# Prologue PSUM sharing, split mask preparation, a direct tail of the softmax denominator, and reordered steps around the half boundaries and the kernel's end

A Trainium2 kernel in Tile, reviewed for correctness before it was run.

## The reference

~~~python
import numpy as np
import jax
import jax.numpy as jnp
def _softmax(x, axis=-1):
    return jax.nn.softmax(x, axis=axis)
def _gelu(x):
    return jax.nn.gelu(x, approximate=True)
def _silu(x):
    return jax.nn.silu(x)
def _sigmoid(x):
    return jax.nn.sigmoid(x)
def _layernorm(x, axis=-1, eps=1e-05):
    m = jnp.mean(x, axis=axis, keepdims=True)
    v = jnp.var(x, axis=axis, keepdims=True)
    return (x - m) / jnp.sqrt(v + eps)
def _scatter_add(tgt, idx, src, axis=0):
    return tgt.at[idx].add(src)
def _segment_sum(src, seg, n):
    return jax.ops.segment_sum(src, seg, n)
kernel_name = 'mk_adaln_ffn_d1_seqx_r2_d1fd78'
def setup_inputs(seed: int=0):
    np.random.seed(seed)
    _w = jnp.asarray
    def _rec_inputs():
        import jax
        import jax.numpy as jnp
        _rk = jax.random.key(seed)
        x = 7.22e-05 + 1 * jax.random.normal(jax.random.fold_in(_rk, 1), (8, 512, 1024), jnp.float32)
        _lenS = 512 - jax.random.randint(jax.random.fold_in(_rk, 7), (8,), 0, max(1, 512 // 4) + 1, jnp.int32)
        _lenS2 = 512 - jax.random.randint(jax.random.fold_in(_rk, 8), (8,), 0, max(1, 512 // 4) + 1, jnp.int32)
        cond_2048 = jax.random.bernoulli(jax.random.fold_in(_rk, 11), 0.8975, (8, 1024)).astype(jnp.float32)
        return (x, cond_2048)
    x, cond_2048 = _rec_inputs()
    def _L0_cond_setup():
        import jax, jax.numpy as jnp
        import numpy as np
        import math
        D_MODEL = 512
        NUM_HEAD = 16
        NEG_INF = -1e+30
        key = jax.random.key(seed)
        k_x, k_m, k_q, k_k, k_v = jax.random.split(key, 5)
        B, C, T = (4, D_MODEL, 1024)
        x = jax.random.normal(k_x, (B, C, T), dtype=jnp.float32)
        mask = (jax.random.uniform(k_m, (B, T)) < 0.9).astype(jnp.float32)
        limit = math.sqrt(6.0 / (C + C))
        Wq = jax.random.uniform(k_q, (C, C), minval=-limit, maxval=limit, dtype=jnp.float32)
        Wk = jax.random.uniform(k_k, (C, C), minval=-limit, maxval=limit, dtype=jnp.float32)
        Wv = jax.random.uniform(k_v, (C, C), minval=-limit, maxval=limit, dtype=jnp.float32)
        b = jnp.zeros((1,), dtype=jnp.float32)
        return {'x': x, 'mask': mask, 'Wq': Wq, 'Wk': Wk, 'Wv': Wv, 'b': b}
    _L0_cond_all = _L0_cond_setup()
    _L0_cond_in = {k: v for k, v in _L0_cond_all.items() if k in ('Wq', 'Wk', 'Wv', 'b')}
    del _L0_cond_all
    def _L0_ffn_setup():
        import jax, jax.numpy as jnp
        import numpy as np
        EPS = 1e-07
        def per_token_quant_int8(x, eps=EPS):
            absmax = jnp.max(jnp.abs(x), axis=-1, keepdims=True)
            scale = jnp.maximum(absmax, eps) / 127.0
            q = jnp.clip(jnp.round(x / scale), -128, 127).astype(jnp.int8)
            return (q, scale)
        key = jax.random.key(seed)
        k1, k2, k3, k4 = jax.random.split(key, 4)
        B, S, IN, OUT = (4, 2048, 1024, 1024)
        x = jax.random.normal(k1, (B, S, IN), dtype=jnp.float32)
        weight = jax.random.randint(k2, (OUT, IN), -127, 128, dtype=jnp.int32).astype(jnp.int8)
        w_scale = jax.random.uniform(k3, (OUT, 1), dtype=jnp.float32) * 0.01 + 0.0001
        bias = jax.random.normal(k4, (OUT,), dtype=jnp.float32)
        return {'x': x, 'weight': weight, 'w_scale': w_scale, 'bias': bias}
    _L0_ffn_all = _L0_ffn_setup()
    _L0_ffn_in = {k: v for k, v in _L0_ffn_all.items() if k in ('weight', 'w_scale', 'bias')}
    del _L0_ffn_all
    return {'x': x, 'cond_2048': cond_2048, 'L0_cond_Wq': _L0_cond_in['Wq'], 'L0_cond_Wk': _L0_cond_in['Wk'], 'L0_cond_Wv': _L0_cond_in['Wv'], 'L0_cond_b': _L0_cond_in['b'], 'L0_ffn_weight': _L0_ffn_in['weight'], 'L0_ffn_w_scale': _L0_ffn_in['w_scale'], 'L0_ffn_bias': _L0_ffn_in['bias']}
def reference(x, cond_2048, L0_cond_Wq, L0_cond_Wk, L0_cond_Wv, L0_cond_b, L0_ffn_weight, L0_ffn_w_scale, L0_ffn_bias):
    import jax
    import jax.numpy as jnp
    def _L0_cond_ref(x, mask, Wq, Wk, Wv, b):
        import jax, jax.numpy as jnp
        import numpy as np
        import math
        D_MODEL = 512
        NUM_HEAD = 16
        NEG_INF = -1e+30
        B, C, T = x.shape
        H = NUM_HEAD
        Dh = C // H
        def proj(W):
            y = jnp.einsum('oc,bct->bto', W, x)
            return y.reshape(B, T, H, Dh).transpose(0, 2, 1, 3)
        Q, K, V = (proj(Wq), proj(Wk), proj(Wv))
        att = jnp.einsum('bhqd,bhkd->bhqk', Q, K) * (1.0 / math.sqrt(Dh))
        att = att + b[0]
        m = mask[:, None, None, :]
        att = att * m + (1.0 - m) * NEG_INF
        att = jax.nn.softmax(att, axis=-1)
        y = jnp.einsum('bhqk,bhkd->bhqd', att, V)
        y = y.transpose(0, 2, 1, 3).reshape(B, T, C)
        return y.transpose(0, 2, 1)
    def _L0_ffn_ref(x, weight, w_scale, bias):
        import jax, jax.numpy as jnp
        import numpy as np
        EPS = 1e-07
        def per_token_quant_int8(x, eps=EPS):
            absmax = jnp.max(jnp.abs(x), axis=-1, keepdims=True)
            scale = jnp.maximum(absmax, eps) / 127.0
            q = jnp.clip(jnp.round(x / scale), -128, 127).astype(jnp.int8)
            return (q, scale)
        q, in_scale = per_token_quant_int8(x)
        acc = jnp.einsum('bsk,nk->bsn', q, weight, preferred_element_type=jnp.int32)
        out = acc.astype(jnp.float32) * in_scale * w_scale[:, 0] + bias
        return out.astype(jnp.float16)
    x = x + _L0_ffn_ref(_L0_cond_ref(x, cond_2048, L0_cond_Wq, L0_cond_Wk, L0_cond_Wv, L0_cond_b), L0_ffn_weight, L0_ffn_w_scale, L0_ffn_bias)
    return x
_drawn_inputs = setup_inputs
def setup_inputs(seed=0):
    import zlib
    import numpy as np
    out = dict(_drawn_inputs(seed))
    spreads = {}
    factors = {}
    for name, (base, spread) in spreads.items():
        noise = np.random.default_rng([zlib.crc32(name.encode()), seed]).standard_normal(out[name].shape)
        drawn = base * np.exp(spread * noise) if base else spread * noise
        out[name] = jnp.asarray(drawn.astype(out[name].dtype))
    for name, factor in factors.items():
        out[name] = (out[name] * factor).astype(out[name].dtype)
    return out
~~~

## The kernel before

This version passed the check below.

~~~python
import math
from contextlib import ExitStack
import concourse.bass as bass
import concourse.tile as tile
from concourse import mybir
from concourse.masks import make_identity
from concourse._compat import with_exitstack
F32 = mybir.dt.float32
F16 = mybir.dt.float16
BF = mybir.dt.bfloat16
I8 = mybir.dt.int8
I32 = mybir.dt.int32
F32R = mybir.dt.float32r
AF = mybir.ActivationFunctionType
ALU = mybir.AluOpType
AX = mybir.AxisListType
PSUM = bass.MemoryType.PSUM
P = 128
DH = 32
HG = P // DH
HALF = 512
NEG = 1e30
HIGH = 3.0e38
ROUND = 12582912.0
EPS = 1e-7
@with_exitstack
def kernel_body(
    ctx: ExitStack,
    tc: tile.TileContext,
    x: bass.AP,
    cond: bass.AP,
    condT: bass.AP,
    wqT: bass.AP,
    wkT: bass.AP,
    wvT: bass.AP,
    att_b: bass.AP,
    w8T: bass.AP,
    w_scale: bass.AP,
    bias: bass.AP,
    out: bass.AP,
):
    nc = tc.nc
    B, C, T = x.shape
    N = out.shape[2]
    NG = C // P
    NT = T // P
    NH = T // HALF
    HN = HALF // P
    n_groups = B * NG
    n_halves = n_groups * NH
    n_steps = n_halves * NT
    SG = NH * NT
    UH = HG * HN
    SCALE = 1.0 / math.sqrt(DH)
    const = ctx.enter_context(tc.tile_pool(name="const", bufs=1))
    xpool = ctx.enter_context(tc.tile_pool(name="x", bufs=5))
    mpool = ctx.enter_context(tc.tile_pool(name="mask", bufs=2))
    qkpool = ctx.enter_context(tc.tile_pool(name="qk", bufs=2))
    stack = ctx.enter_context(tc.tile_pool(name="stack", bufs=4))
    epool = ctx.enter_context(tc.tile_pool(name="e", bufs=3))
    small = ctx.enter_context(tc.tile_pool(name="small", bufs=2))
    work = ctx.enter_context(tc.tile_pool(name="work", bufs=1))
    ps_s = ctx.enter_context(tc.tile_pool(name="ps_s", bufs=2, space=PSUM))
    ps_m = ctx.enter_context(tc.tile_pool(name="ps_m", bufs=1, space=PSUM))
    ps_av = ctx.enter_context(tc.tile_pool(name="ps_av", bufs=1, space=PSUM))
    ps_job = ctx.enter_context(tc.tile_pool(name="ps_job", bufs=1, space=PSUM))
    def bank(name, dtype=F32, shape=(P, HALF)):
        return ps_job.tile(list(shape), dtype, tag="job", name=name)
    x_sb = {}
    def load_x(b, c):
        x_sb[b, c] = xpool.tile([P, T], F32, tag="x", name=f"x_{b}_{c}")
        nc.sync.dma_start(x_sb[b, c], x[b, c * P : (c + 1) * P, :])
    w_qk = {}
    def load_w(i, which):
        cols = slice(i % NG * P, (i % NG + 1) * P)
        name, src = (("wq", wqT), ("wk", wkT))[which]
        w = const.tile([P, NG, P], F32, tag=name, name=f"{name}_{i}")
        nc.sync.dma_start(w, src[:, cols].rearrange("(c p) o -> p c o", p=P))
        w_qk[i, which] = w
    wv_sb = const.tile([P, NG, C], F32, tag="wv", name="wv")
    load_w(0, 0)
    load_x(0, 0)
    load_x(0, 1)
    nb = const.tile([P, 1], F32, tag="nb", name="nb")
    nc.sync.dma_start(nb, att_b[0].partition_broadcast(P))
    cT = const.tile([P, B, NT], F32, tag="cT", name="cT")
    nc.sync.dma_start(cT, condT)
    nc.vector.tensor_scalar(nb, nb, NEG, None, ALU.add)
    ident = const.tile([P, P], BF, tag="ident", name="ident")
    make_identity(nc, ident)
    ones_b = const.tile([P, P], BF, tag="ones_b", name="ones_b")
    nc.gpsimd.memset(ones_b, 1.0)
    ones_f = const.tile([P, DH], F32, tag="ones_f", name="ones_f")
    nc.gpsimd.memset(ones_f, 1.0)
    rounding = const.tile([P, 2], F32, tag="rounding", name="rounding")
    nc.gpsimd.memset(rounding[:, 0:1], ROUND)
    nc.gpsimd.memset(rounding[:, 1:2], -ROUND)
    parts = []
    for a in range(2):
        part = const.tile([P, HN, HG, DH], BF, tag=f"part{a}", name=f"part{a}")
        nc.gpsimd.memset(part, 0.0)
        parts.append(part)
    w8_sb = const.tile([P, NT, N], BF, tag="w8", name="w8_sb")
    ws_sb = const.tile([P, N], F32, tag="ws", name="ws_sb")
    bias_sb = const.tile([P, N], F32, tag="bias", name="bias_sb")
    def load_ffn():
        nc.sync.dma_start(ws_sb, w_scale[0].partition_broadcast(P))
        nc.sync.dma_start(bias_sb, bias[0].partition_broadcast(P))
        for k in range(NT):
            w8 = work.tile([P, N // 4], I32, tag=("o", "o16")[k % 2], name=f"w8raw_{k}")
            nc.sync.dma_start(w8, w8T[k * P : (k + 1) * P, :])
            nc.gpsimd.tensor_copy(w8_sb[:, k, :], w8.bitcast(I8))
    masks = {}
    def load_mask(b):
        raw = work.tile([P, T], F32, tag="xr", name=f"mask_{b}")
        nc.sync.dma_start(raw, cond[b].partition_broadcast(P))
        masks[b] = raw
    def prepare_mask(b):
        raw = masks[b]
        top = mpool.tile([P, 1], F32, tag="top", name=f"top_{b}")
        nc.vector.tensor_reduce(top, raw, AX.X, ALU.max)
        row = mpool.tile([P, T], BF, tag="row", name=f"row_{b}")
        nc.vector.tensor_scalar(row, raw, top, nb, ALU.subtract, ALU.mult)
        kbias = mpool.tile([P, NT], F32, tag="kbias", name=f"kbias_{b}")
        nc.vector.tensor_scalar(kbias, cT[:, b, :], top, nb, ALU.subtract, ALU.mult)
        masks[b] = row, top, kbias
    full = {}
    splits = {}
    def project(i, which, h, part):
        b, g = divmod(i, NG)
        name = "qk"[which]
        w = w_qk[i, which]
        cols = slice(h * HALF, (h + 1) * HALF)
        if part == 0:
            jobs[name] = bank(f"{name}ps_{i}_{h}")
        acc = jobs[name]
        for c in range(part * NG // 2, (part + 1) * NG // 2):
            nc.tensor.matmul(acc, w[:, c, :], x_sb[b, c][:, cols], start=(c == 0), stop=(c == NG - 1))
        if part == 0:
            return
        if h == 0:
            high = work.tile([P, T], F32R, tag=f"{name}h", name=f"{name}h_{i}")
            low = work.tile([P, T], F32R, tag=f"{name}l", name=f"{name}l_{i}")
            splits[i, which] = high, low
        high, low = splits[i, which]
        f = qkpool.tile([P, HALF], F32, tag=f"{name}{h}", name=f"{name}f_{i}_{h}")
        full[i, which, h] = f
        top = masks[b][1]
        for dst in (high[:, cols], f):
            if which == 0:
                nc.scalar.activation(dst, acc, AF.Copy, scale=top)
            else:
                nc.scalar.copy(dst, acc)
        def rest():
            if which == 0:
                nc.vector.scalar_tensor_tensor(
                    low[:, cols], acc, top, high[:, cols].bitcast(F32), ALU.mult, ALU.subtract
                )
            else:
                nc.vector.tensor_tensor(
                    low[:, cols], acc, high[:, cols].bitcast(F32), ALU.subtract
                )
        later.append(rest)
    v_sb = {}
    def project_v(i, h, part):
        b, g = divmod(i, NG)
        HK = NT // 2
        if part == 0:
            jobs["v"] = bank(f"vps_{i}_{h}", shape=(P, HK, P))
        if h == 0 and part == 0:
            v_sb[i] = work.tile([P, NT, P], F32, tag="v", name=f"v_{i}", bufs=2)
        acc = jobs["v"]
        for t in range(part * HK // 2, (part + 1) * HK // 2):
            k = h * HK + t
            for c in range(NG):
                nc.tensor.matmul(
                    acc[:, t, :],
                    x_sb[b, c][:, k * P : (k + 1) * P],
                    wv_sb[:, c, g * P : (g + 1) * P],
                    start=(c == 0),
                    stop=(c == NG - 1),
                )
        if part == 1:
            nc.scalar.copy(v_sb[i][:, h * HK : (h + 1) * HK, :], acc)
    stacks = {}
    def stack_head(i, j, which):
        order = ((0, 0, 1, 1), (0, 1, 0, 1))[which]
        high_low = splits[i, which]
        s = stack.tile([P, T], F32R, tag="qk"[which], name=f"{'qk'[which]}s_{i}_{j}")
        for a, part in enumerate(order):
            nc.sync.dma_start(
                s[a * DH : (a + 1) * DH, :].bitcast(F32),
                high_low[part][j * DH : (j + 1) * DH, :].bitcast(F32),
            )
        stacks[i, j, which] = s
    tops = {}
    def maxima(k):
        X, u = divmod(k, UH)
        i, h = divmod(X, NH)
        j, n = divmod(u, HN)
        q, kk = stacks[i, j, 0], stacks[i, j, 1]
        row = masks[i // NG][0]
        if u == 0:
            tops[X] = small.tile([P, HN, HG], F32, tag="tops", name=f"tops_{X}")
        acc = ps_m.tile([P, NH, HALF], F32, tag="m", name=f"mps_{k}")
        n0 = h * HN + n
        for a in range(NH):
            nc.tensor.matmul(
                acc[:, a, :],
                q[:, n0 * P : (n0 + 1) * P],
                kk[:, a * HALF : (a + 1) * HALF],
                start=True,
                stop=True,
            )
        rest = work.tile([P, T], BF, tag="rest", name=f"rest_{k}")
        nc.vector.tensor_tensor_reduce(
            out=rest,
            in0=acc.rearrange("p h t -> p (h t)"),
            in1=row,
            scale=-1.0,
            scalar=HIGH,
            op0=ALU.add,
            op1=ALU.min,
            accum_out=tops[X][:, n, j : j + 1],
        )
    shifts = {}
    def split_tops(X):
        left = tops.pop(X)
        part = parts[X % 2]
        for s in range(3):
            piece = part[:, :, :, s]
            nc.gpsimd.tensor_copy(piece, left)
            if s < 2:
                nc.gpsimd.tensor_tensor(left, left, piece, ALU.subtract)
    def place_tops(X):
        tr = bank(f"trps_{X}", BF, (P, HN, P))
        for n in range(HN):
            nc.tensor.transpose(tr[:, n, :], parts[X % 2][:, n].rearrange("p j r -> p (j r)"), ident)
        shifts[X] = small.tile([P, HN, P], BF, tag="shift", name=f"shift_{X}")
        nc.vector.tensor_copy(shifts[X], tr)
    exps = {}
    sums = {}
    def scores(s):
        X, kc = divmod(s, NT)
        i, h = divmod(X, NH)
        kbias = masks[i // NG][2]
        q = full[i, 0, h]
        kh, k0 = divmod(kc, HN)
        k = full[i, 1, kh]
        shift = shifts[X].rearrange("p n t -> p (n t)")
        accs = [ps_s.tile([P, 2, HALF], F32, tag="s", name=f"sps_{s}_{a}") for a in range(2)]
        for j in range(HG):
            r = slice(j * DH, (j + 1) * DH)
            nc.tensor.matmul(
                accs[j // 2][:, j % 2, :], ones_b[r, :], shift[r, :], start=True, stop=False
            )
        for j in range(HG):
            r = slice(j * DH, (j + 1) * DH)
            nc.tensor.matmul(
                accs[j // 2][:, j % 2, :],
                k[r, k0 * P : (k0 + 1) * P],
                q[r, :],
                start=False,
                stop=True,
            )
        e = epool.tile([P, HG, HALF], F32, tag="e", name=f"e_{s}")
        for a, acc in enumerate(accs):
            nc.scalar.activation(
                e[:, 2 * a : 2 * a + 2, :], acc, AF.Exp, bias=kbias[:, kc : kc + 1], scale=SCALE
            )
        exps[s] = e
    def add_up(s):
        X, kc = divmod(s, NT)
        if kc == 0:
            return
        if kc == 1:
            sums[X] = work.tile([P, HG, HALF], F32, tag="sum", name=f"sum_{X}", bufs=2)
        other = exps[s - 1] if kc == 1 else sums[X]
        pieces = HG if s % SG in (9, 15) else 1
        for a in range(pieces):
            js = slice(a * HG // pieces, (a + 1) * HG // pieces)
            nc.gpsimd.tensor_tensor(sums[X][:, js, :], other[:, js, :], exps[s][:, js, :], ALU.add)
    accs_av = {}
    ys = {}
    def product(s):
        X, kc = divmod(s, NT)
        i, h = divmod(X, NH)
        if kc == 0:
            accs_av[X] = ps_av.tile([P, HALF], F32, tag="av", name=f"av_{X}")
        for j in range(HG):
            r = slice(j * DH, (j + 1) * DH)
            nc.tensor.matmul(
                accs_av[X][r, :],
                v_sb[i][:, kc, r],
                exps[s][:, j, :],
                start=(kc == 0),
                stop=(kc == NT - 1),
            )
        if kc == NT - 1:
            if h == 0:
                ys[i] = work.tile([P, T], F32, tag="y", name=f"y_{i}", bufs=2)
            nc.scalar.copy(ys[i][:, h * HALF : (h + 1) * HALF], accs_av.pop(X))
    dens = {}
    def denominators(X):
        acc = bank(f"dps_{X}")
        for j in range(HG):
            nc.tensor.matmul(
                acc[j * DH : (j + 1) * DH, :], ones_f, sums[X][:, j, :], start=True, stop=True
            )
        del sums[X]
        dens[X] = work.tile([P, HALF], F32, tag="den", name=f"den_{X}")
        nc.vector.tensor_copy(dens[X], acc)
    def normalise(X, step):
        i, h = divmod(X, NH)
        d = dens[X]
        if step < HN:
            piece = d[:, step * P : (step + 1) * P]
            nc.vector.reciprocal(piece, piece)
        else:
            y = ys[i][:, h * HALF : (h + 1) * HALF]
            nc.vector.tensor_tensor(y, y, d, ALU.mult)
    quants = {}
    def quantise(i, step):
        y = ys[i]
        if step == 0:
            scale = small.tile([P, 1], F32, tag="scale", name=f"scale_{i}")
            nc.vector.tensor_reduce(scale, y, AX.X, ALU.max, apply_absolute_value=True)
            nc.vector.tensor_scalar(scale, scale, EPS, 1.0 / 127.0, ALU.max, ALU.mult)
            inv = small.tile([P, 1], F32, tag="inv", name=f"inv_{i}")
            nc.vector.reciprocal(inv, scale)
            quants[i] = inv, scale
        elif step == 1:
            nc.scalar.activation(y, y, AF.Identity, bias=rounding[:, 0:1], scale=quants[i][0])
        else:
            qt = work.tile([P, T], BF, tag="qt", name=f"qt_{i}")
            nc.scalar.activation(qt, y, AF.Identity, bias=rounding[:, 1:2])
            del ys[i]
            quants[i] = qt, quants[i][1]
    outs = {}
    def turn(i):
        qt, scale = quants.pop(i)
        tr = bank(f"qtps_{i}", BF, (P, NT, P))
        for k in range(NT):
            nc.tensor.transpose(tr[:, k, :], qt[:, k * P : (k + 1) * P], ident)
        qT = work.tile([P, NT, P], BF, tag="qT", name=f"qT_{i}")
        nc.vector.tensor_scalar(qT, tr, -128.0, 127.0, ALU.max, ALU.min)
        outs[i] = qT, scale
    def linear(i, h):
        b, g = divmod(i, NG)
        if h == 0:
            xr = work.tile([P, T], F32, tag="xr", name=f"xr_{i}")
            nc.sync.dma_start(xr, x[b, g * P : (g + 1) * P, :])
            o = work.tile([P, N], F32, tag="o", name=f"o_{i}")
            o16 = work.tile([P, N], F16, tag="o16", name=f"o16_{i}")
            outs[i] += xr, o, o16
        qT, scale, xr, o, o16 = outs[i]
        cols = slice(h * HALF, (h + 1) * HALF)
        acc = bank(f"fps_{i}_{h}")
        for k in range(NT):
            nc.tensor.matmul(acc, qT[:, k, :], w8_sb[:, k, cols], start=(k == 0), stop=(k == NT - 1))
        def rest():
            nc.vector.scalar_tensor_tensor(
                o[:, cols], acc, scale, ws_sb[:, cols], ALU.mult, ALU.mult
            )
        def finish():
            nc.gpsimd.tensor_tensor(o16[:, cols], o[:, cols], bias_sb[:, cols], ALU.add)
            nc.gpsimd.tensor_tensor(o[:, cols], o16[:, cols], xr[:, cols], ALU.add)
            if h == NH - 1:
                nc.sync.dma_start(out[b, g * P : (g + 1) * P, :], o)
                del outs[i]
        later.append(rest)
        next_step.append(finish)
    ctx.enter_context(
        tc.manual_schedule(
            engines={
                mybir.EngineType.PE,
                mybir.EngineType.DVE,
                mybir.EngineType.Activation,
                mybir.EngineType.Pool,
            }
        )
    )
    jobs = {}
    later = []
    next_step = []
    def flush(items):
        while items:
            items.pop(0)()
    LEAD = 1
    Q0 = 13 - 2 * SG
    def group(i):
        return 0 <= i < n_groups
    def half(X):
        return 0 <= X < n_halves
    def before_units(i, slot):
        if slot == 6 and group(i - 1):
            denominators(2 * i - 1)
        if slot == 12 and group(i):
            denominators(2 * i)
        if slot in (7, 15):
            X = 2 * i + (1 if slot == 7 else 2)
            if half(X):
                place_tops(X)
    def between_units(i, slot):
        if slot in (13, 14) and group(i + 2):
            project(i + 2, 0, 0, slot - 13)
        if slot in (0, 1) and group(i + 1):
            project(i + 1, 0, 1, slot)
        if 2 <= slot < 6 and group(i + 1):
            h, part = divmod(slot - 2, 2)
            project(i + 1, 1, h, part)
        if 8 <= slot < 12 and group(i + 1):
            h, part = divmod(slot - 8, 2)
            project_v(i + 1, h, part)
        if slot == 15 and group(i - 1):
            turn(i - 1)
        if slot in (6, 12) and group(i - 2):
            linear(i - 2, slot // 12)
    def after_units(i, slot):
        if 6 <= slot <= 10 and group(i - 1):
            normalise(2 * i - 1, slot - 6)
        if slot >= 12 and group(i):
            normalise(2 * i, slot - 12)
        if slot == 0 and group(i - 1):
            normalise(2 * i - 2, 4)
        if 11 <= slot <= 13 and group(i - 1):
            quantise(i - 1, slot - 11)
        if group(i + 1):
            b, g = divmod(i + 1, NG)
            if slot in (1, 2, 4, 6):
                stack_head(i + 1, (slot + 1) // 2 if slot > 1 else 0, 0)
            if slot in (5, 6):
                stack_head(i + 1, slot - 5, 1)
                if slot == 6:
                    stack_head(i + 1, 2, 1)
                    stack_head(i + 1, 3, 1)
            if slot in (2, 6) and group(i + 2):
                load_w(i + 2, slot // 6)
            if g == NG - 2 and slot == 13 and b + 1 < B:
                load_mask(b + 1)
            if g == NG - 1 and b + 1 < B:
                if slot == 1:
                    prepare_mask(b + 1)
                if slot == 7:
                    load_x(b + 1, 0)
                if slot == 11:
                    for c in range(1, NG):
                        load_x(b + 1, c)
    load_mask(0)
    load_x(0, 2)
    load_x(0, 3)
    load_w(0, 1)
    prepare_mask(0)
    for s in range(Q0, n_steps):
        i, slot = divmod(s, SG)
        if s >= 0:
            scores(s)
        if s >= 1:
            product(s - 1)
        late = s % NT == NT - 1
        if late and half((s + 1) // NT):
            split_tops((s + 1) // NT)
        flush(next_step)
        if late and s >= 1:
            add_up(s - 1)
        if s >= 0 and s % NT != NT - 2:
            add_up(s)
        before_units(i, slot)
        k = 2 * (s + NT + LEAD)
        if 0 <= k < n_halves * UH:
            maxima(k)
        between_units(i, slot)
        if 0 <= k < n_halves * UH:
            maxima(k + 1)
        flush(later)
        after_units(i, slot)
        if s == 8 - SG:
            load_ffn()
        if s == 3 - SG:
            nc.sync.dma_start(wv_sb, wvT.rearrange("(c p) o -> p c o", p=P))
    last = n_groups - 1
    product(n_steps - 1)
    normalise(2 * last, 4)
    denominators(2 * last + 1)
    for h in range(NH):
        linear(last - 1, h)
        flush(later)
        flush(next_step)
    for step in range(5):
        normalise(2 * last + 1, step)
    for step in range(3):
        quantise(last, step)
    turn(last)
    for h in range(NH):
        linear(last, h)
        flush(later)
        flush(next_step)
def kernel(
    x,
    cond_2048,
    L0_cond_Wq,
    L0_cond_Wk,
    L0_cond_Wv,
    L0_cond_b,
    L0_ffn_weight,
    L0_ffn_w_scale,
    L0_ffn_bias,
):
    import numpy as np
    import concourse.bacc as bacc
    from concourse.bass_utils import run_bass_kernel_spmd as run
    x = np.asarray(x)
    cond = np.asarray(cond_2048)
    B, C, T = x.shape
    n_out = np.asarray(L0_ffn_weight).shape[0]
    ins = {
        "x": x,
        "cond": cond,
        "condT": cond.reshape(B, T // P, P).transpose(2, 0, 1),
        "wqT": np.asarray(L0_cond_Wq).T,
        "wkT": np.asarray(L0_cond_Wk).T,
        "wvT": np.asarray(L0_cond_Wv).T,
        "att_b": np.asarray(L0_cond_b).reshape(1, 1),
        "w8T": np.ascontiguousarray(np.asarray(L0_ffn_weight).T).view(np.int32),
        "w_scale": np.asarray(L0_ffn_w_scale).reshape(1, n_out),
        "bias": np.asarray(L0_ffn_bias).reshape(1, n_out),
    }
    nc = bacc.Bacc("TRN2", target_bir_lowering=False, num_devices=1)
    arrays, args = {}, []
    for name, a in ins.items():
        a = np.ascontiguousarray(a)
        arrays[f"in_{name}"] = a
        args.append(
            nc.dram_tensor(
                f"in_{name}", a.shape, mybir.dt.from_np(a.dtype), kind="ExternalInput"
            ).ap()
        )
    args.append(nc.dram_tensor("out_0", (B, C, n_out), F32, kind="ExternalOutput").ap())
    with tile.TileContext(nc) as tc:
        kernel_body(tc, *args)
    r = run(nc, [arrays], core_ids=[0])
    return r.results[0]["out_0"]
~~~

## The change

The change shortens the prologue, the half boundaries and the tail of a software-pipelined attention and int8 FFN kernel. Before the first scores, the idle score banks serve the first projections and two thirds of the early maxima units. The mask row moves from the Vector engine to two Scalar passes spread over steps. At each half boundary where maxima units are left, one is issued ahead of the product, so that the Vector engine has work while the tops are split. For the last half the final two exponent tiles go straight into the denominator matmul instead of through Pool additions, and the closing linear, quantise and turn work is interleaved.

~~~diff
--- before.py
+++ after.py
@@ -50,8 +50,9 @@
     n_halves = n_groups * NH
     n_steps = n_halves * NT
     SG = NH * NT
     UH = HG * HN
+    NOT_SUMMED = 2
     SCALE = 1.0 / math.sqrt(DH)
     const = ctx.enter_context(tc.tile_pool(name="const", bufs=1))
     xpool = ctx.enter_context(tc.tile_pool(name="x", bufs=5))
     mpool = ctx.enter_context(tc.tile_pool(name="mask", bufs=2))
@@ -63,9 +64,12 @@
     ps_s = ctx.enter_context(tc.tile_pool(name="ps_s", bufs=2, space=PSUM))
     ps_m = ctx.enter_context(tc.tile_pool(name="ps_m", bufs=1, space=PSUM))
     ps_av = ctx.enter_context(tc.tile_pool(name="ps_av", bufs=1, space=PSUM))
     ps_job = ctx.enter_context(tc.tile_pool(name="ps_job", bufs=1, space=PSUM))
+    early = ["projections"]
     def bank(name, dtype=F32, shape=(P, HALF)):
+        if early[0] == "projections":
+            return ps_s.tile(list(shape), dtype, tag="s", name=name)
         return ps_job.tile(list(shape), dtype, tag="job", name=name)
     x_sb = {}
     def load_x(b, c):
         x_sb[b, c] = xpool.tile([P, T], F32, tag="x", name=f"x_{b}_{c}")
@@ -114,17 +118,25 @@
     def load_mask(b):
         raw = work.tile([P, T], F32, tag="xr", name=f"mask_{b}")
         nc.sync.dma_start(raw, cond[b].partition_broadcast(P))
         masks[b] = raw
-    def prepare_mask(b):
-        raw = masks[b]
-        top = mpool.tile([P, 1], F32, tag="top", name=f"top_{b}")
-        nc.vector.tensor_reduce(top, raw, AX.X, ALU.max)
-        row = mpool.tile([P, T], BF, tag="row", name=f"row_{b}")
-        nc.vector.tensor_scalar(row, raw, top, nb, ALU.subtract, ALU.mult)
-        kbias = mpool.tile([P, NT], F32, tag="kbias", name=f"kbias_{b}")
-        nc.vector.tensor_scalar(kbias, cT[:, b, :], top, nb, ALU.subtract, ALU.mult)
-        masks[b] = row, top, kbias
+    def prepare_mask(b, step):
+        if step == 0:
+            raw = masks[b]
+            top = mpool.tile([P, 1], F32, tag="top", name=f"top_{b}")
+            nc.vector.tensor_reduce(top, raw, AX.X, ALU.max)
+            less = mpool.tile([P, 1], F32, tag="less", name=f"less_{b}")
+            nc.vector.tensor_scalar(less, top, -1.0, None, ALU.mult)
+            kbias = mpool.tile([P, NT], F32, tag="kbias", name=f"kbias_{b}")
+            nc.vector.tensor_scalar(kbias, cT[:, b, :], top, nb, ALU.subtract, ALU.mult)
+            row = mpool.tile([P, T], BF, tag="row", name=f"row_{b}")
+            masks[b] = row, top, kbias, raw, less
+        elif step == 1:
+            _, _, _, raw, less = masks[b]
+            nc.scalar.activation(raw, raw, AF.Identity, bias=less)
+        else:
+            row, _, _, raw, _ = masks[b]
+            nc.scalar.activation(row, raw, AF.Copy, scale=nb)
     full = {}
     splits = {}
     def project(i, which, h, part):
         b, g = divmod(i, NG)
@@ -201,9 +213,10 @@
         q, kk = stacks[i, j, 0], stacks[i, j, 1]
         row = masks[i // NG][0]
         if u == 0:
             tops[X] = small.tile([P, HN, HG], F32, tag="tops", name=f"tops_{X}")
-        acc = ps_m.tile([P, NH, HALF], F32, tag="m", name=f"mps_{k}")
+        pool, tag = (ps_s, "s") if early[0] and k % 3 else (ps_m, "m")
+        acc = pool.tile([P, NH, HALF], F32, tag=tag, name=f"mps_{k}")
         n0 = h * HN + n
         for a in range(NH):
             nc.tensor.matmul(
                 acc[:, a, :],
@@ -270,14 +283,14 @@
             )
         exps[s] = e
     def add_up(s):
         X, kc = divmod(s, NT)
-        if kc == 0:
+        if kc == 0 or s >= n_steps - NOT_SUMMED:
             return
         if kc == 1:
             sums[X] = work.tile([P, HG, HALF], F32, tag="sum", name=f"sum_{X}", bufs=2)
         other = exps[s - 1] if kc == 1 else sums[X]
-        pieces = HG if s % SG in (9, 15) else 1
+        pieces = HG if s % SG in (10, 15) else 1
         for a in range(pieces):
             js = slice(a * HG // pieces, (a + 1) * HG // pieces)
             nc.gpsimd.tensor_tensor(sums[X][:, js, :], other[:, js, :], exps[s][:, js, :], ALU.add)
     accs_av = {}
@@ -302,13 +315,20 @@
             nc.scalar.copy(ys[i][:, h * HALF : (h + 1) * HALF], accs_av.pop(X))
     dens = {}
     def denominators(X):
         acc = bank(f"dps_{X}")
-        for j in range(HG):
-            nc.tensor.matmul(
-                acc[j * DH : (j + 1) * DH, :], ones_f, sums[X][:, j, :], start=True, stop=True
-            )
-        del sums[X]
+        terms = [sums.pop(X)]
+        if X == n_halves - 1:
+            terms += [exps[s] for s in range(n_steps - NOT_SUMMED, n_steps)]
+        for a, term in enumerate(terms):
+            for j in range(HG):
+                nc.tensor.matmul(
+                    acc[j * DH : (j + 1) * DH, :],
+                    ones_f,
+                    term[:, j, :],
+                    start=(a == 0),
+                    stop=(a == len(terms) - 1),
+                )
         dens[X] = work.tile([P, HALF], F32, tag="den", name=f"den_{X}")
         nc.vector.tensor_copy(dens[X], acc)
     def normalise(X, step):
         i, h = divmod(X, NH)
@@ -342,9 +362,11 @@
         tr = bank(f"qtps_{i}", BF, (P, NT, P))
         for k in range(NT):
             nc.tensor.transpose(tr[:, k, :], qt[:, k * P : (k + 1) * P], ident)
         qT = work.tile([P, NT, P], BF, tag="qT", name=f"qT_{i}")
-        nc.vector.tensor_scalar(qT, tr, -128.0, 127.0, ALU.max, ALU.min)
+        later.append(
+            lambda: nc.vector.tensor_scalar(qT, tr, -128.0, 127.0, ALU.max, ALU.min)
+        )
         outs[i] = qT, scale
     def linear(i, h):
         b, g = divmod(i, NG)
         if h == 0:
@@ -438,10 +460,10 @@
                 load_w(i + 2, slot // 6)
             if g == NG - 2 and slot == 13 and b + 1 < B:
                 load_mask(b + 1)
             if g == NG - 1 and b + 1 < B:
-                if slot == 1:
-                    prepare_mask(b + 1)
+                if slot < 3:
+                    prepare_mask(b + 1, slot)
                 if slot == 7:
                     load_x(b + 1, 0)
                 if slot == 11:
                     for c in range(1, NG):
@@ -449,29 +471,37 @@
     load_mask(0)
     load_x(0, 2)
     load_x(0, 3)
     load_w(0, 1)
-    prepare_mask(0)
+    for step in range(3):
+        prepare_mask(0, step)
     for s in range(Q0, n_steps):
         i, slot = divmod(s, SG)
+        if s == -NT - LEAD:
+            early[0] = "maxima"
+        if s == 0:
+            early[0] = None
         if s >= 0:
             scores(s)
+        k = 2 * (s + NT + LEAD)
+        units = 0 <= k < n_halves * UH
+        late = s % NT == NT - 1
+        if late and units:
+            maxima(k)
         if s >= 1:
             product(s - 1)
-        late = s % NT == NT - 1
         if late and half((s + 1) // NT):
             split_tops((s + 1) // NT)
         flush(next_step)
         if late and s >= 1:
             add_up(s - 1)
         if s >= 0 and s % NT != NT - 2:
             add_up(s)
         before_units(i, slot)
-        k = 2 * (s + NT + LEAD)
-        if 0 <= k < n_halves * UH:
+        if units and not late:
             maxima(k)
         between_units(i, slot)
-        if 0 <= k < n_halves * UH:
+        if units:
             maxima(k + 1)
         flush(later)
         after_units(i, slot)
         if s == 8 - SG:
@@ -481,17 +511,20 @@
     last = n_groups - 1
     product(n_steps - 1)
     normalise(2 * last, 4)
     denominators(2 * last + 1)
-    for h in range(NH):
-        linear(last - 1, h)
-        flush(later)
-        flush(next_step)
     for step in range(5):
         normalise(2 * last + 1, step)
-    for step in range(3):
+    linear(last - 1, 0)
+    quantise(last, 0)
+    flush(later)
+    linear(last - 1, 1)
+    for step in range(1, 3):
         quantise(last, step)
+    flush(later)
+    flush(next_step)
     turn(last)
+    flush(later)
     for h in range(NH):
         linear(last, h)
         flush(later)
         flush(next_step)
~~~

## The check

The check is the build for the chip, then a run in the instruction-level simulator with its race detector on. The run must end, and the outputs must be finite and agree with the reference within bounds. The ways it can end:

A. it passes
B. a data race: two accesses to the same memory (SBUF, PSUM or DRAM) that nothing orders, a PSUM bank conflict among them
C. a semaphore race: a wait that different increments can meet, or an increment or clear that is not ordered with a wait and can change what the wait sees
D. deadlock or hang: instructions wait on each other for ever, whether the build finds the cycle, the simulator stops, or the run times out
E. NaN or inf turns up in an output or on the way
F. wrong values: finite, but they differ from the reference by more than the check allows
G. a read of memory that was never written or still holds another tile's data, or an access out of bounds
H. the build refuses the kernel: no space, an operand or instruction that the hardware rules do not allow, or a check of the builder such as low-precision accumulation
I. the chip stops the program with an error

## The review, before the run

Sizes: `n_groups` = 32, `n_halves` = 64, `n_steps` = 512, `SG` = 16, and `s` runs from -19. PE, DVE, ACT and Pool keep program order, so slot cycles and indices come first.

**PSUM slots.** The pools still take 4 + 2 + 1 + 1 = 8 banks.
- While `early[0]` is "projections", `bank` serves only q and k of group 0: qps at s = -19/-18 and -16/-15, kps at -14/-13 and -12/-11. Each is evacuated in its second step by two ACT copies and the flushed `rest`. A one-bank tile fits a two-bank "s" slot.
- From s = -9 `bank` returns to `ps_job`, so `project_v(0)`, `project(1,0,0)` and `place_tops(0)` never touch `ps_s`.
- Maxima k = 0..17 run there. k % 3 = 1 or 2 rotates the two `ps_s` slots and k % 3 = 0 uses `ps_m`. The last two, k = 16 and 17, are each read by one DVE reduce already queued, so `scores(0)` obtains both slots. No cycle.

**Late reorder.** At s = 8X-1, `maxima(k)` has k = 16(X+1), so it opens `tops[X+1]` before `split_tops(X)` pops `tops[X]`. "tops" has two buffers, and `tops[X-1]` was released eight steps earlier. The tops of X are complete because k = 16X+15 ran at s = 8X-2. At slot 7 the unit needs the next group's stacks, issued by slot 6. Its `ps_m` wait is on the previous step's reduce, which needs nothing later on PE.

**Mask.** `load_mask(b+1)` is at slot 13 of group 4b+1, after `finish` has read the old `xr`. Steps 0, 1 and 2 run at slots 0..2 of group 4b+2. The next `xr` user is `linear` at slot 6, and the first user of the new `top` outside `prepare_mask` is `project` at slot 14. Tuple positions 0, 1 and 2 keep their meaning. `raw + less`, then times `nb`, gives 0 or -1e30 in bf16, as before. `kbias` reads `cT`, not the overwritten `raw`. `row` is written at step 2, well before its first maxima.

**Denominator (the least trusted place).** For X = 63, steps 504..511, `add_up` covers 504..509, since kc = 1 takes `exps[504]`. Steps 510 and 511 return early, on both call paths. `denominators(63)` adds exactly `exps[510]` and `exps[511]`: no term is lost or doubled. "e" has three buffers and nothing is allocated after 511, so both tiles can stay live until `denominators(63)` reads them.

The four groups are open together in one bank but write partitions 0–31, 32–63, 64–95 and 96–127. The Trainium skill page "PSUM — Partial Sum Buffer" says a starting matmul clears written-bits only over its bank and the quadrants it writes. `product` already relies on this interleaving. Other X have one term with start and stop both true, as before.

**Deferred `turn`.** The lambda captures that call's own `qT` and `tr`. It is flushed in the same step after `maxima(k+1)`, whose matmuls need only the earlier reduce. The next `ps_job` user is `project` at slot 0, later on PE. `qT` is next read by `linear` at slot 6, or in the tail after an explicit `flush(later)`.

**Tail.** `normalise(62, 4)` precedes `denominators(63)`, which reuses the single "den" buffer. `linear(30, 0)`'s `rest` is flushed before `linear(30, 1)` takes the job bank. Both `finish` closures run in order, and only the second deletes `outs[30]`. `scale` has two buffers for groups 30 and 31. `turn(31)` gets the job bank after the second `rest`, and its `qT` write waits on `linear(30, 1)`, earlier on PE.

**Space and operands.** By count SBUF is near 208,200 bytes per partition against about 212,992 usable; `less` adds two [P,1] tiles. Per-partition bias on Identity and scale on Copy already occur in the kernel.

**Numerics.** Only the summation order in the last half changes, in fp32.

**Synchronisation.** There are no manual semaphores; every new access is a tracked tile access.

Chances: A 93%, B 1%, C 0.5%, D 2%, E 0.5%, F 1%, G 0.5%, H 1%, I 0.5%.
Forecast: A

## The result

The version passed the check. It also gave the right result on a Trainium2 chip.

## An earlier try

An earlier version of this change deadlocked:

~~~text
DeadlockException: Deadlock detected!
Tile xr_31_21967 (needed by I-21968, InstDMACopy from kernel.py::374) is waiting for a slot of tag 'xr' of pool 'work' (bufs=1); all of that tag's slots are held by xr_30_21919.
Tile fps_30_0_21923 (needed by I-21924, InstMatmult from kernel.py::382) is waiting for a slot of tag 'job' of pool 'ps_job' (bufs=1); all of that tag's slots are held by dps_63_21898.
Tile den_63_21911 (needed by I-21912, InstTensorCopy from kernel.py::332) is waiting for a slot of tag 'den' of pool 'work' (bufs=1); all of that tag's slots are held by den_62_21808.
If the tiles on a line above must be live at the same time, raise bufs= for their tag or give some of them another tag.
  line 570, in kernel: with tile.TileContext(nc) as tc:
~~~

From that version to this one:

~~~diff
--- before.py
+++ after.py
@@ -65,9 +65,9 @@
     ps_m = ctx.enter_context(tc.tile_pool(name="ps_m", bufs=1, space=PSUM))
     ps_av = ctx.enter_context(tc.tile_pool(name="ps_av", bufs=1, space=PSUM))
     ps_job = ctx.enter_context(tc.tile_pool(name="ps_job", bufs=1, space=PSUM))
-    early = [True]
+    early = ["projections"]
     def bank(name, dtype=F32, shape=(P, HALF)):
-        if early[0]:
+        if early[0] == "projections":
             return ps_s.tile(list(shape), dtype, tag="s", name=name)
         return ps_job.tile(list(shape), dtype, tag="job", name=name)
     x_sb = {}
@@ -476,8 +476,10 @@
         prepare_mask(0, step)
     for s in range(Q0, n_steps):
         i, slot = divmod(s, SG)
+        if s == -NT - LEAD:
+            early[0] = "maxima"
         if s == 0:
-            early[0] = False
+            early[0] = None
         if s >= 0:
             scores(s)
         k = 2 * (s + NT + LEAD)
@@ -508,8 +510,8 @@
             nc.sync.dma_start(wv_sb, wvT.rearrange("(c p) o -> p c o", p=P))
     last = n_groups - 1
     product(n_steps - 1)
+    normalise(2 * last, 4)
     denominators(2 * last + 1)
-    normalise(2 * last, 4)
     for step in range(5):
         normalise(2 * last + 1, step)
     linear(last - 1, 0)
~~~

## Which parts matter

Each of these was run through the same check:

- the change without its part at lines 306 to 346 (from `for j in range(HG):`) of the kernel before: gave wrong values ("output 0 (8, 512, 1024): relative error 2.300e-02 (under 2e-2 is asked for); farthest at (7, 407, 650): -11.134847640991211 for -9.486410140991211")

## Why

Pool, DVE, ACT and PE run in written order here (`tc.manual_schedule`). Most of the risk is therefore a one-buffer tag whose next writer is written ahead of the previous tile's last reader.

**The "den" slot in the tail.** The earlier try decides this. It wrote `denominators(2 * last + 1)` first and `normalise(2 * last, 4)` after it.
- In code order, `den_62` is made at slot 12 of group 31, where `denominators(2 * i)` runs.
- Next to claim the slot is the waiter, the `tensor_copy` that first writes `den_63`.
- The last reader of `den_62` comes only after that: the multiply `nc.vector.tensor_tensor(y, y, d, ALU.mult)` in `normalise(62, 4)`.

Both instructions are on DVE. The copy waited for a slot that only a later DVE instruction could free. The other two lines of the message follow from this. `dps_63` kept the job bank because the copy never read it, so `fps_30_0` had no slot. Group 30 then never finished with `xr_30`, so `xr_31` had none. This version puts `normalise(2 * last, 4)` first, as the kernel before did. The main loop has the same order: step 4 at slot 0, `denominators(2 * i - 1)` at slot 6.

That try also left `bank` on `ps_s` until step 0. The message names `xr`, `job` and `den` but not `s`, so it does not show that this routing was at fault.

**The shortened sum.** `add_up` now returns at `s >= n_steps - NOT_SUMMED`, that is for 510 and 511. The sum of half 63 then covers 504..509, and `terms += [exps[s] for s in range(n_steps - NOT_SUMMED, n_steps)]` supplies the other two. The run without the part from line 306 to 346 gave wrong values.
- That part holds both the `denominators` edit and the deferred `turn`. Reverting `turn` only issues the same clamp sooner, so the values point to the denominators.
- With six of eight key tiles counted, the second half of group 31 is divided by too little.
- The farthest element, (7, 407, 650), has batch 7 and channel 407. It lies in channels 384..511, which are group 31.

`exps[510]` and `exps[511]` stay live until `denominators(63)` reads them, and "e" has three buffers and nothing follows 511, so no later tile waits for their slots. The four accumulations open together in one bank start at partitions 0, 32, 64 and 96. The Trainium skill ("PSUM — Partial Sum Buffer") has a starting matmul clear written-bits only in the quadrants it writes. Four groups within one quadrant, each with its own starting matmul, would not be safe.

**The late maxima unit.** At s = 8X-1 it opens `tops[X+1]` while `tops[X]` waits for `split_tops(X)`. "tops" has two buffers, and the last unit of X ran at 8X-2. With one buffer its reduce would wait on a split of X whose Pool copies are issued later in the same step (not run).

**The mask.** `raw` is last read at step 2. Slots 0..2 come before the next `xr` tile at slot 6, before the first `top` read outside `prepare_mask`, in the second part of `project`, at slot 14, and before the first use of `row` a group later. `kbias` reads `cT`, so overwriting `raw` does not touch it.

**The deferred clamp.** `turn(last)` is followed by `flush(later)`. Without that line, the matmuls of `linear(last, 0)` would be written ahead of the clamp that first writes the `qT` they read (not run).

The evidence does not settle the prologue routing, the moved unit, the split mask or the changed `pieces` slots one by one; none was left out alone. Nor does any run shown measure speed.

## On a chip

The simulator pass leaves open whether hardware written-bits keep the four interleaved accumulations of `denominators(63)` apart; the skill page on PSUM reports groups in different quadrants of a bank as independent. The version also gave the right result on a Trainium2 chip, as stated above, so that point held in the run made. Speed on the chip rests on nothing shown.

## The review in hindsight

The forecast was right. Two steps carried it. One was the count that half 63 adds exactly `exps[510]` and `exps[511]`: the run without that part gave wrong values, the farthest of them in group 31, where the count puts them.

The other was the sentence "`normalise(62, 4)` precedes `denominators(63)`, which reuses the single "den" buffer." The earlier try had the reverse order and failed on it.

The review named the order but not what the reverse would do: the copy into `den_63` stuck on DVE ahead of the only instruction that frees `den_62`. It gave its least trust to the denominator's terms, live tiles and written-bits. The slot order a line away deserved as much.

The SBUF figure was given as a bare total, so a reader cannot check it from the text.

## What to carry to other kernels

When steps of a manually scheduled kernel are reordered, take each tag with one buffer and check that the last reader of the old tile is written before the first writer of the new one; on one engine the reverse order deadlocks, as "den" did here. Read a deadlock message for the line whose waiter stands ahead of the holder's last reader on the same engine; the other lines can be its consequences. When a change skips terms in one place and adds them in another, count the index ranges of both, since one half alone can give finite wrong values, as the skipping did here. Accumulations interleaved in one PSUM bank, each with its own starting matmul, should sit in different 32-partition quadrants.
